# A change to a kernel

A Trainium2 kernel in raw Bass. Each change is traced through the code before it is run; then its result is given, and at the end why.

## The inputs

From the reference program:

~~~python
kernel_name = 'mk_vit_tower_cls_d2_tok_img768_r4_31c7b2'
~~~

The reference program's inputs, by name, type and shape:

~~~text
x: float32 [32, 3, 128, 128]
cls_tok: float32 [1, 1, 192]
L0_tok_a1_n1g: float32 [147]
L0_tok_a1_n1b: float32 [147]
L0_tok_a1_kqvw: float32 [147, 192]
L0_tok_a1_kqvb: float32 [192]
L0_tok_a1_projw: float32 [64, 64]
L0_tok_a1_projb: float32 [64]
L0_tok_a1_n2g: float32 [64]
L0_tok_a1_n2b: float32 [64]
L0_tok_a1_w1: float32 [64, 64]
L0_tok_a1_b1: float32 [64]
L0_tok_a1_w2: float32 [64, 64]
L0_tok_a1_b2: float32 [64]
L0_tok_a1_w: float32 [32, 64]
L0_tok_a2_n1g: float32 [576]
L0_tok_a2_n1b: float32 [576]
L0_tok_a2_kqvw: float32 [576, 192]
L0_tok_a2_kqvb: float32 [192]
L0_tok_a2_projw: float32 [64, 64]
L0_tok_a2_projb: float32 [64]
L0_tok_a2_n2g: float32 [64]
L0_tok_a2_n2b: float32 [64]
L0_tok_a2_w1: float32 [64, 64]
L0_tok_a2_b1: float32 [64]
L0_tok_a2_w2: float32 [64, 64]
L0_tok_a2_b2: float32 [64]
L0_tok_a2_w: float32 [32, 64]
L0_tok_proj_w: float32 [576, 192]
L0_tok_proj_b: float32 [192]
L0_attn_QW_w: float32 [192, 192]
L0_attn_QW_b: float32 [192]
L0_attn_KW_w: float32 [192, 192]
L0_attn_KW_b: float32 [192]
L0_attn_VW_w: float32 [192, 192]
L0_attn_VW_b: float32 [192]
L0_attn_OW_w: float32 [192, 192]
L0_attn_OW_b: float32 [192]
L0_ffn_ln1_g: float32 [192]
L0_ffn_ln1_b: float32 [192]
L0_ffn_qkv_w: float32 [576, 192]
L0_ffn_proj_w: float32 [192, 192]
L0_ffn_proj_b: float32 [192]
L0_ffn_ln2_g: float32 [192]
L0_ffn_ln2_b: float32 [192]
L0_ffn_gate_w: float32 [8, 192]
L0_ffn_gate_b: float32 [8]
L0_ffn_w1: float32 [8, 768, 192]
L0_ffn_b1: float32 [8, 768]
L0_ffn_w2: float32 [8, 192, 768]
L0_ffn_b2: float32 [8, 192]
L1_attn_A_w1: float32 [192, 384]
L1_attn_A_b1: float32 [384]
L1_attn_A_w2: float32 [384, 16]
L1_attn_A_b2: float32 [16]
L1_attn_B_w1: float32 [192, 384]
L1_attn_B_b1: float32 [384]
L1_attn_B_w2: float32 [384, 16]
L1_attn_B_b2: float32 [16]
L1_attn_C_w1: float32 [192, 384]
L1_attn_C_b1: float32 [384]
L1_attn_C_w2: float32 [384, 16]
L1_attn_C_b2: float32 [16]
L1_attn_d_w1: float32 [192, 192]
L1_attn_d_b1: float32 [192]
L1_attn_d_w2: float32 [192, 192]
L1_attn_d_b2: float32 [192]
L1_attn_D_param: float32 [192]
L1_attn_log_dt: float32 [192]
L1_ffn_Wg: float32 [8, 192]
L1_ffn_bg: float32 [8]
L1_ffn_W1: float32 [8, 469, 192]
L1_ffn_W2: float32 [8, 469, 192]
L1_ffn_W3: float32 [8, 192, 469]
~~~

## The kernel

This version passes the check below. Parts that the changes do not touch are left out, as marked.

~~~python
from contextlib import ExitStack
import concourse.bass as bass
from concourse import mybir
from concourse.alu_op_type import AluOpType as ALU
ACT = mybir.ActivationFunctionType
F32 = mybir.dt.float32
I32, U32 = mybir.dt.int32, mybir.dt.uint32
AX_X = mybir.AxisListType.X
PARTS = 128
BANK = 512
IMAGES, CHANNELS, SIDE = 32, 3, 128
EMB, FEATS = 64, 32
EPS = 1e-5
def dram(ap, offset, dims):
    return bass.AP(ap.tensor, offset, [list(d) for d in dims])
def spread(ap, axis, n):
    shape = list(ap.shape)
    return ap.unsqueeze(axis).broadcast_to(shape[:axis] + [n] + shape[axis:])
def wait(eng, sem, n):
    if not isinstance(n, int) or n > 0:
        eng.wait_ge(sem, n)
# ... lines 22 to 24 left out
    def sbuf(self, name, shape, dtype=F32):
        return self.ctx.enter_context(self.nc.sbuf_tensor(f"{self.name}_{name}", shape, dtype))
    def psum(self):
        return self.ctx.enter_context(self.nc.psum_tensor(f"{self.name}_psum", [PARTS, 8 * BANK], F32))
    def sem(self, name):
        return self.nc.alloc_semaphore(name=f"{self.name}_{name}")
# ... lines 31 to 39 left out
        self.zeros = st.sbuf("pad_zeros", [PARTS, PAD_COLS * 2])
# ... lines 41 to 77 left out
        st = Stage(nc, ctx, name)
        ps = st.psum()
        ident = st.sbuf("ident", [PARTS, PARTS])
# ... lines 81 to 91 left out
        X = [st.sbuf(f"X{p}", [PARTS, 21, 35] if first else [PARTS, 4, dim]) for p in range(2)]
# ... lines 93 to 181 left out
            def _(act):
                if first:
                    pad.inside(act, s_sent)
                    pad.edges(act)
                    pad.arrived(act)
                act.wait_ge(s_ready, 1)
                for i in range(early):
                    load(act, i, i)
            @block.gpsimd
            def _(pool):
                make_identity(nc, pool, ident, s_id)
# ... lines 193 to 251 left out
        stats = st.sbuf("stats", [PARTS, tiles, 1 if first else 2, 6])
# ... lines 253 to 274 left out
        G = st.sbuf("G", [PARTS, tiles // 2, PARTS])
# ... lines 276 to 293 left out
        def live(i):
            return 0 <= i < steps if isinstance(i, int) else True
        def schedule(eng, body):
            for t in range(6):
                body(t, t % 2)
            with eng.Fori(6, steps, 2) as t:
                body(t, 0)
                body(t + 1, 1)
            for t in range(steps, steps + 4):
                body(t, t % 2)
        block = ctx.enter_context(nc.Block())
# ... lines 305 to 326 left out
            def body(t, p):
                if live(t) and not (isinstance(t, int) and t < early):
                    load(sp, t, p)
                if isinstance(t, int) and t == 1:
                    border()
                if live(t - 4):
                    store(t - 4, p)
# ... lines 334 to 434 left out
            def finish(i, p):
                dve.wait_ge(s["m2"], i + 1)
                dve.wait_ge(s["yb"], i + 1)
                wait(dve, s["out%d" % p], twice(16 * out_dmas, i - 2, p))
                nc.vector.tensor_tensor(O[p][:].rearrange("p t e -> p (t e)"), bank(1, half), yb[:].rearrange("p t e -> p (t e)"),
                                        ALU.add).then_inc(s["fin"], 1)
# ... lines 441 to 449 left out
                    dve.sem_inc(s["gate"], 1)
# ... lines 451 to 455 left out
                    dve.sem_inc(s["gate"], 1)
# ... lines 457 to 631 left out
        st = Stage(nc, ctx, name)
        ps = st.psum()
        ident = st.sbuf("ident", [PARTS, PARTS])
# ... lines 635 to 643 left out
        X = [st.sbuf(f"X{p}", [PARTS, 21, 35]) for p in range(2)]
# ... lines 645 to 651 left out
        def copy(eng, i, p):
            eng.dma_start(dram(rows_c, i * IMG + 2 * LINE, [(SIDE, CHANNELS), (LINE, SIDE), (1, SIDE)]),
                          dram(image, i * (CHANNELS * SIDE * SIDE), [(SIDE * SIDE, CHANNELS), (SIDE, SIDE), (1, SIDE)])).then_inc(s["copied%d" % p], 16)
# ... lines 655 to 825 left out
        R = st.sbuf("R", [PARTS, tiles, SLOT])
        stats = st.sbuf("stats", [PARTS, tiles, 6])
# ... lines 828 to 847 left out
        G = st.sbuf("G", [PARTS, tiles // 2, PARTS])
# ... lines 849 to 862 left out
        def live(i):
            return 0 <= i < steps if isinstance(i, int) else True
        def schedule(eng, body, end=steps):
            for t in range(6):
                body(t, t % 2)
            with eng.Fori(6, end, 2) as t:
                body(t, 0)
                body(t + 1, 1)
            for t in range(end, steps + 4):
                body(t, t % 2)
        block = ctx.enter_context(nc.Block())
# ... lines 874 to 976 left out
            def finish(i, p):
                dve.wait_ge(s["m2"], i + 1)
                dve.wait_ge(s["yb"], i + 1)
                wait(dve, s["out%d" % p], twice(16 * OUT_DMAS, i - 2, p))
                nc.vector.tensor_tensor(O[p][:].rearrange("p t e -> p (t e)"), bank(1, half), yb[:].rearrange("p t e -> p (t e)"),
                                        ALU.add).then_inc(s["fin"], 1)
# ... lines 983 to 991 left out
                    dve.sem_inc(s["gate"], 1)
# ... lines 993 to 996 left out
                    dve.sem_inc(s["gate"], 1)
# ... lines 998 to 1157 left out
DIM, SEQ, HALF = 192, 65, 96
TOKENS = IMAGES * SEQ
TILE, NTILE = 104, 20
def project(nc, src, dst, w, b, cls):
    steps, dim, taps = IMAGES // 2, 576, 9
    ktiles = [(128 * k, 128) for k in range(4)] + [(512, 65)]
    with ExitStack() as ctx:
        st = Stage(nc, ctx, "proj")
        ps = st.psum()
        ident = st.sbuf("ident", [PARTS, PARTS])
        W = st.sbuf("W", [PARTS, 5, DIM])
        DEPTH = 4
        X = [st.sbuf(f"X{p}", [PARTS, dim + 1]) for p in range(DEPTH)]
        XT = st.sbuf("XT", [PARTS, 5, PARTS])
        O = [st.sbuf(f"O{p}", [PARTS, DIM]) for p in range(2)]
        s_w, s_id, s_ones, s_cls = st.sem("w"), st.sem("id"), st.sem("ones"), st.sem("cls")
        s_in = [st.sem(f"in{p}") for p in range(DEPTH)]
        s_out = [st.sem(f"out{p}") for p in range(2)]
        s_t, s_ts, s_t5, s_mm, s_o = st.sem("t"), st.sem("ts"), st.sem("t5"), st.sem("mm"), st.sem("o")
        block = ctx.enter_context(nc.Block())
# ... lines 1178 to 1202 left out
        def _(pool):
            make_identity(nc, pool, ident, s_id)
            for x in X:
                last = nc.gpsimd.memset(x[:, dim:], 1.0)
            last.then_inc(s_ones, 1)
# ... lines 1208 to 1229 left out
        def _(act):
            for i in range(steps):
                act.wait_ge(s_t, 5 * i + 4)
                nc.scalar.copy(XT[:, 0:4, :].rearrange("p k c -> p (k c)"), ps[:, 0:BANK]).then_inc(s_ts, 1)
        @block.vector
        def _(dve):
            for i in range(steps):
                dve.wait_ge(s_t, 5 * i + 5)
                nc.vector.tensor_copy(XT[0:EMB + 1, 4, :], ps[0:EMB + 1, BANK:BANK + PARTS]).then_inc(s_t5, 1)
                dve.wait_ge(s_mm, i + 1)
                wait(dve, s_out[i % 2], 16 * (i // 2))
                nc.vector.tensor_copy(O[i % 2][:], ps[:, (2 + i % 2) * BANK:(2 + i % 2) * BANK + DIM]).then_inc(s_o, 1)
# ... lines 1242 to 1253 left out
def attention(nc, name, src, raw, rows, known, stats, w, second):
    HG = 6
    with ExitStack() as ctx:
        st = Stage(nc, ctx, name)
        xT = st.sbuf("xT", [HALF + 1, 2, TOKENS])
        ident = st.sbuf("ident", [PARTS, PARTS])
# ... lines 1260 to 1265 left out
        with ExitStack() as ctx2:
# ... lines 1267 to 1275 left out
            COLS, NCH, WB = 416, 5, 4
# ... lines 1277 to 1394 left out
            def live(i):
                return 0 <= i < IMAGES if isinstance(i, int) else True
            def columns(i):
                return bass.ds(i * SEQ, SEQ)
# ... lines 1399 to 1497 left out
            def _(pe):
                for i in range(NTILE):
                    wait(pe, s_res, i - 7)
                    for kb in range(2):
                        last = nc.tensor.matmul(ps[0:TILE, (i % 8) * BANK:(i % 8) * BANK + DIM], oT[0:HALF + kb, kb, TILE * i:TILE * i + TILE],
                                                WT[0:HALF + kb, kb, 3, :], start=(kb == 0), stop=(kb == 1))
                    last.then_inc(s_pr, 1)
# ... lines 1505 to 1514 left out
STATE = 16
class NormedColumns:
    BANKS = 2
    PER = 4
    COPIES = 2 * (NTILE // PER)
    def __init__(self, nc, st, ps, src, rows, xT, ident, xn, affine=None, raw=None, known=None):
        self.nc, self.ps, self.src, self.rows, self.xT, self.ident, self.xn = nc, ps, src, rows, xT, ident, xn
        self.affine, self.raw, self.rounds = affine, raw, 2 if raw is not None else 1
        self.known = known
        self.stats = st.sbuf("norm_stats", [TILE, NTILE, 6]) if known is None or raw is not None else None
# ... lines 1525 to 1527 left out
        self.gb = st.sbuf("norm_gb", [HALF, 2, 2])
        self.loaded, self.gains, self.ident_done, self.consts, self.stat, self.moment, self.root, self.normed, self.in_psum, self.turned = (
            st.sem("norm_" + n) for n in ("loaded", "gains", "ident", "consts", "stat", "moment", "root", "normed", "in_psum", "turned"))
# ... lines 1531 to 1547 left out
        nc, rows, tmp = self.nc, self.rows, self.tmp
# ... lines 1549 to 1566 left out
    def turn(self, pe, then=None):
# ... lines 1568 to 1592 left out
def state_space(nc, name, rows, known, stats, gains, bandc, w):
    GROUP = 4 * SEQ
# ... lines 1595 to 1597 left out
    COLS = IMAGES * SPAN
    HCOLS = COLS // 2
    NCH = DIM // 8
    UNITS = 2 * NCH
    QUAD = 4 * SPAN
# ... lines 1603 to 1607 left out
    with ExitStack() as ctx:
        st = Stage(nc, ctx, name)
        ident = st.sbuf("ident", [PARTS, PARTS])
# ... lines 1611 to 1617 left out
        with ExitStack() as ctx2:
# ... lines 1619 to 1677 left out
            def _(pool):
# ... lines 1679 to 1682 left out
                for kb in range(2):
                    hot = EW[0:HALF, NCH // 2 * kb:NCH // 2 * (kb + 1), :].rearrange("p j (n r) -> p j n r", r=8)
                    nc.gpsimd.affine_select(out=hot, in_=hot, compare_op=ALU.not_equal, fill=-1.0, base=0,
                                            pattern=[[-8, NCH // 2], [0, STATE], [-1, 8]], channel_multiplier=1).then_inc(s_one, 1)
# ... lines 1687 to 1719 left out
            def l1(ft):
                return (PARTS * ft, PARTS) if ft < 9 else (9 * PARTS + HALF * (ft - 9), HALF)
            @block.tensor
            def _(pe):
# ... lines 1724 to 1741 left out
                for g in range(groups):
                    for ft in range(NL1):
                        c0, rows_ = l1(ft)
# ... lines 1745 to 1755 left out
            def _(act):
# ... lines 1757 to 1761 left out
                def evacuate2(g):
# ... lines 1763 to 1765 left out
                    for i, (_, slot, _) in enumerate(slots):
                        p = slice(32 * slot, 32 * slot + STATE)
                        got = ps[p, 4 * BANK:4 * BANK + GROUP].rearrange("p (i c) -> p i c", c=SEQ)
# ... lines 1769 to 1795 left out
        with ExitStack() as ctx2:
# ... lines 1797 to 1799 left out
            X = [s2.sbuf(f"X{p}", [PARTS, HCOLS]) for p in range(2)]
# ... lines 1801 to 1807 left out
            Y = [ps[:, (6 + p) * BANK:(6 + p) * BANK + QUAD] for p in range(2)]
# ... lines 1809 to 1831 left out
            def _(pool):
                pool.wait_ge(s_rep, 32)
                for n in range(UNITS):
                    _, _, cols = unit(n)
                    pool.wait_ge(s_scan, n + 1)
                    wait(pool, s_acc, n - 1)
                    nc.gpsimd.tensor_tensor(prod[n % 2][:], S[n % 2][:], crep[:, cols], ALU.mult).then_inc(s_prod, 1)
# ... lines 1839 to 1893 left out
            def _(pe):
                for i in range(NTILE):
                    wait(pe, s_res, i - 7)
                    for kb in range(2):
                        c = (i % 8) * BANK + HALF * kb
                        last = nc.tensor.transpose(ps[0:TILE, c:c + HALF], yT[:, kb, TILE * i:TILE * i + TILE], ident[0:HALF, 0:HALF])
                    last.then_inc(s_t, 1)
# ... lines 1901 to 1910 left out
EXPERTS = 8
def experts(nc, name, rows, base, h_out, known, stats, xs, ys, w, gated):
    slots = 1 if gated else 2
    ntiles = (slots * TOKENS + PARTS - 1) // PARTS + EXPERTS - 1
    ntiles += ntiles % 2
# ... lines 1916 to 1939 stand in the diff
            best = [s2.sbuf(f"best{k}", [TILE, NTILE]) for k in range(slots)]
            OH = [s2.sbuf(f"OH{k}", [TILE, NTILE, EXPERTS]) for k in range(slots)]
# ... lines 1942 to 1953 left out
            over = s2.sbuf("over", [TILE, EXPERTS, NTH])
            nt, ntin = s2.sbuf("nt", [TILE, EXPERTS]), s2.sbuf("ntin", [TILE, EXPERTS])
# ... lines 1956 to 1965 stand in the diff
            s_in = [s2.sem(f"in{p}") for p in range(2)]
            s_b, s_t, s_e, s_gate = s2.sem("b"), s2.sem("t"), s2.sem("e"), s2.sem("gate")
            whole = hidden // PARTS
# ... lines 1969 to 1992 left out
            def _(sp):
# ... lines 1994 to 1997 left out
                def body(e, p):
                    wait(sp, s_t, njobs * (e - 1))
                    sp.sem_inc(s_gate, 1)
                    for part in range(parts1):
                        frm = w["w1"][part]
                        sp.dma_start(raw1[p][:, part, 0:whole, :], dram(frm, e * (hidden * DIM), [(DIM, PARTS), (PARTS * DIM, whole), (1, DIM)])).then_inc(s_in[p], 16)
                        if left:
                            sp.dma_start(raw1[p][0:left, part, whole, :], dram(frm, e * (hidden * DIM) + whole * PARTS * DIM, [(DIM, left), (1, DIM)])).then_inc(s_in[p], 16)
                    sp.dma_start(raw2[p][:], dram(w["w2"], e * (hidden * DIM), [(hidden, HALF), (HALF * hidden, 2), (1, hidden)])).then_inc(s_in[p], 16)
                first_experts(body)
                if not gated:
# ... lines 2009 to 2025 stand in the diff
                nc.gpsimd.memset(ones[:], 1.0)
                pool.wait_ge(s_up, 1)
                nc.gpsimd.affine_select(out=upper[:], in_=upper[:], compare_op=ALU.is_gt, fill=0.0, base=0,
# ... lines 2029 to 2041 stand in the diff
                    pe.wait_ge(s_in[p], 16 * ndma * (e - p + 2) // 2 if isinstance(e, int) else (e - p) * (8 * ndma) + 16 * ndma)
                    for n, (kind, a, kb, ts) in enumerate(jobs):
# ... lines 2044 to 2049 left out
                        else:
                            c0, k = ts[0]
# ... lines 2052 to 2062 left out
                def logits(g):
# ... lines 2064 to 2068 left out
                    last.then_inc(s_lg, 1)
                norm.turn(pe, logits)
                def rank():
                    pe.wait_ge(s_oh, 1)
                    pe.wait_ge(s_up, 2)
                    pe.wait_ge(norm.turned, norm.COPIES)
                    flat = both[:].rearrange("p t e -> p (t e)")
# ... lines 2076 to 2081 stand in the diff
                def link(ins):
                    count[0] += 1
                    ins.then_inc(s_v, 1)
                    dve.wait_ge(s_v, count[0])
                dve.wait_ge(s_gt, 1)
                nc.vector.tensor_copy(GT[0:HALF, 0, :], ps[0:HALF, 0:EXPERTS])
                nc.vector.tensor_copy(GT[:, 1, :], ps[0:HALF + 1, EXPERTS:2 * EXPERTS]).then_inc(s_gts, 1)
                norm.normalise(dve)
                nc.vector.memset(chain0[:], 1.0)
                link(nc.vector.memset(start[:], 1.0))
                link(nc.vector.memset(chain0[:, :, 0:1], 0.0))
# ... lines 2093 to 2098 stand in the diff
                for k in range(slots):
                    link(nc.vector.reduce_max(best[k][:], L[:], axis=AX_X))
                    link(nc.vector.tensor_tensor(key[:], L[:], spread(best[k][:], 2, EXPERTS), ALU.is_equal))
# ... lines 2102 to 2122 left out
                link(nc.vector.tensor_tensor(place[:], spread(start[:], 1, NTILE), incl[:].rearrange("p e t -> p t e"), ALU.add))
                link(nc.vector.tensor_tensor(place[:], place[:], ps[0:TILE, BANK:BANK + NTILE * EXPERTS].rearrange("p (t e) -> p t e", e=EXPERTS), ALU.add))
# ... lines 2125 to 2136 stand in the diff
                    link(nc.vector.reciprocal(score[0][:], score[0][:]))
                    link(nc.vector.tensor_tensor(score[1][:], score[1][:], score[0][:], ALU.mult))
            @block.scalar
            def _(act):
                def body(e, p):
                    for n, (kind, a, kb, ts) in enumerate(jobs):
                        act.wait_ge(s_t, njobs * e + n + 1)
                        b = (3 + n % nbanks) * BANK
                        if kind == 1:
                            c0 = a * hidden + ts[0][0]
                            k = sum(x[1] for x in ts)
                            to = W1[0:HALF, kb, bass.ds(e, 1), c0:c0 + k].rearrange("p a c -> p (a c)")
                            nc.scalar.copy(to, ps[0:HALF, b:b + k]).then_inc(s_e, 1)
                        else:
                            k = ts[0][1]
                            to = W2[0:k, a, bass.ds(e, 1), :].rearrange("p a c -> p (a c)")
                            nc.scalar.copy(to, ps[0:k, b:b + DIM]).then_inc(s_e, 1)
                first_experts(body)
                norm.copy(act)
                other_experts(act, body)
# ... lines 2157 to 2222 stand in the diff
                        for f, (c0, k) in enumerate(fts):
# ... lines 2224 to 2355 stand in the diff
    def under(prefix, names):
        return {n: a[prefix + n] for n in names}
    xrows = scratch("xrows", [IMAGES, SIDE + 4, CHANNELS, SIDE])
    t1 = scratch("t1", [IMAGES, 33, 33, EMB])
    t2 = scratch("t2", [IMAGES, 17, 17, EMB])
# ... lines 2361 to 2368 stand in the diff
    second = {"w": {c: (a["L0_ffn_qkv_w"], DIM * i) for i, c in enumerate("qkv")}, "b": {"o": a["L0_ffn_proj_b"]},
              "lng": a["L0_ffn_ln1_g"], "lnb": a["L0_ffn_ln1_b"]}
# ... lines 2371 to 2403 left out
~~~

## The check

Each version is built for the chip and then run in the instruction-level simulator with its race detector on. The run must end, and the outputs must be finite and agree with the reference within bounds. A version can fail by a data race, a semaphore race, a deadlock, NaN or inf, wrong values, a read of memory that it has not written, or a refusal by the build. The simulator fills memory that was never written with NaN and refuses most reads of bytes that still belong to an earlier tile.

## Change 1, to the kernel above

~~~diff
--- before.py
+++ after.py
@@ -1916,24 +1916,27 @@
     hidden = 469 if gated else 768
     fts = [(c, min(PARTS, hidden - c)) for c in range(0, hidden, PARTS)]
     nft = len(fts)
-    wide = 2 * hidden if gated else hidden
-    cut = hidden if gated else hidden // 2
+    cut = hidden if gated else 384
+    direct = not gated
+    ROWS = 4096
+    XW = 2 * DIM if gated else DIM
     with ExitStack() as ctx:
         st = Stage(nc, ctx, name)
-        pos = [st.sbuf(f"pos{k}", [TILE, NTILE], U32) for k in range(slots)]
+        source = st.sbuf("source", [PARTS, ntiles], U32)
+        target = st.sbuf("target", [PARTS, ntiles], U32)
         score = [st.sbuf(f"score{k}", [TILE, NTILE]) for k in range(slots)]
         texp = st.sbuf("texp", [1, ntiles], I32)
         ident = st.sbuf("ident", [PARTS, PARTS])
-        W1 = st.sbuf("W1", [HALF + 1, 2, EXPERTS, wide])
+        W1 = st.sbuf("W1", [HALF + 1, 2, EXPERTS, 2 * cut])
         W2 = st.sbuf("W2", [PARTS, nft, EXPERTS, DIM])
         B2 = None if gated else st.sbuf("B2", [PARTS, EXPERTS, DIM])
         with ExitStack() as ctx2:
             s2 = Stage(nc, ctx2, name + "_route")
-            xT = s2.sbuf("xT", [HALF + 1, 2, TOKENS])
+            xT = s2.sbuf("xT", [TILE, 2, TOKENS])
             xn = s2.sbuf("xn", [TILE, NTILE, DIM])
             ps = s2.psum()
             norm = NormedColumns(nc, s2, ps, None, rows, xT, ident, xn, None if gated else (w["lng"], w["lnb"]), known=known)
-            zeros = s2.sbuf("zeros", [PARTS, 4 * DIM])
+            zeros = s2.sbuf("zeros", [1, XW])
             graw = s2.sbuf("graw", [EXPERTS, DIM + 1])
             GT = s2.sbuf("GT", [HALF + 1, 2, EXPERTS])
             L = s2.sbuf("L", [TILE, NTILE, EXPERTS])
@@ -1956,10 +1959,21 @@
             start = s2.sbuf("start", [TILE, EXPERTS])
             place = s2.sbuf("place", [TILE, NTILE, EXPERTS])
             pf = s2.sbuf("pf", [TILE, NTILE])
+            pos = s2.sbuf("pos", [TILE, NTILE], U32)
+            low_i, high_i = s2.sbuf("low_i", [TILE, NTILE], U32), s2.sbuf("high_i", [TILE, NTILE], U32)
+            low, high = s2.sbuf("low", [TILE, NTILE]), s2.sbuf("high", [TILE, NTILE])
+            lane_i, lane = s2.sbuf("lane_i", [TILE, PARTS], I32), s2.sbuf("lane", [TILE, PARTS])
+            tile_i, tile = s2.sbuf("tile_i", [TILE, ntiles], I32), s2.sbuf("tile", [TILE, ntiles])
+            token_i = [s2.sbuf(f"token_i{k}", [TILE, NTILE], I32) for k in range(slots)]
+            token = [s2.sbuf(f"token{k}", [TILE, NTILE]) for k in range(slots)]
+            flatT = xT[:].rearrange("p a c -> p (a c)")
+            inlane = [s2.sbuf("inlane", [TILE, NTILE, PARTS])[:], flatT[:, 0:NTILE * PARTS].rearrange("p (t l) -> p t l", l=PARTS)]
+            intile = [s2.sbuf(f"intile{k}", [TILE, NTILE, ntiles]) for k in range(slots)]
+            away = s2.sbuf("away", [PARTS, ntiles])
             tge = s2.sbuf("tge", [1, ntiles, EXPERTS])
             te = s2.sbuf("te", [1, ntiles])
-            s_g, s_fill, s_zero, s_gt, s_gts, s_lg, s_cst, s_v, s_oh, s_rank, s_pos, s_exp, s_sc, s_up = (
-                s2.sem(n) for n in ("g", "fill", "zero", "gt", "gts", "lg", "cst", "v", "oh", "rank", "pos", "exp", "sc", "up"))
+            s_g, s_keep, s_zero, s_gt, s_gts, s_lg, s_cst, s_v, s_oh, s_rank, s_slot, s_exp, s_inv, s_up = (
+                s2.sem(n) for n in ("g", "keep", "zero", "gt", "gts", "lg", "cst", "v", "oh", "rank", "slot", "exp", "inv", "up"))
             parts1 = 2 if gated else 1
             raw1 = [s2.sbuf(f"raw1{p}", [PARTS, parts1, nft, DIM]) for p in range(2)]
             raw2 = [s2.sbuf(f"raw2{p}", [HALF, 2, hidden]) for p in range(2)]
@@ -2009,17 +2023,24 @@
                     sp.dma_start(W1[HALF:HALF + 1, 1, :, :].rearrange("p e c -> p (e c)"), dram(w["b1"], 0, [(EXPERTS * hidden, 1), (1, EXPERTS * hidden)])).then_inc(s_b, 16)
                     sp.dma_start(B2[:].rearrange("p e c -> p (e c)"), dram(w["b2"], 0, [(0, PARTS), (1, EXPERTS * DIM)])).then_inc(s_b, 16)
                 sp.wait_ge(s_zero, 1)
-                for n in range(0, ntiles, 4):
-                    sp.dma_start(dram(xs, n * PARTS * DIM, [(4 * DIM, PARTS), (1, 4 * DIM)]), zeros[:]).then_inc(s_fill, 16)
+                sp.dma_start(dram(xs, 0, [(XW, 1), (1, XW)]), zeros[:]).then_inc(s_keep, 16)
+                sp.wait_ge(norm.normed, NTILE)
+                sp.dma_start(dram(xs, XW, [(XW, TILE), (TILE * XW, NTILE), (1, DIM)]), xn[:]).then_inc(s_keep, 16)
+                if gated:
+                    sp.dma_start(dram(xs, XW + DIM, [(XW, TILE), (TILE * XW, NTILE), (1, DIM)]), rows[:]).then_inc(s_keep, 16)
                 other_experts(sp, body)
                 if not gated:
                     sp.wait_ge(s_b, 32)
-                sp.wait_ge(s_fill, 16 * (ntiles // 4))
+                sp.wait_ge(s_keep, 48 if gated else 32)
             @block.gpsimd
             def _(pool):
                 norm.constants(pool)
                 nc.gpsimd.iota(order_i[:], pattern=[[-1, EXPERTS]], base=EXPERTS, channel_multiplier=0)
                 nc.gpsimd.iota(thr_i[:], pattern=[[PARTS, NTH]], base=0, channel_multiplier=0)
+                nc.gpsimd.iota(lane_i[:], pattern=[[1, PARTS]], base=0, channel_multiplier=0)
+                nc.gpsimd.iota(tile_i[:], pattern=[[1, ntiles]], base=0, channel_multiplier=0)
+                for k in range(slots):
+                    nc.gpsimd.iota(token_i[k][:], pattern=[[TILE, NTILE]], base=1 + ROWS * k, channel_multiplier=1)
                 nc.gpsimd.iota(tn_i[:], pattern=[[1, ntiles]], base=0, channel_multiplier=0).then_inc(s_cst, 1)
                 pool.wait_ge(s_cst, 1)
                 nc.gpsimd.memset(upper[:], 1.0).then_inc(s_up, 1)
@@ -2029,13 +2050,6 @@
                                         pattern=[[1, TILE]], channel_multiplier=-1).then_inc(s_up, 1)
                 nc.gpsimd.memset(zeros[:], 0.0).then_inc(s_zero, 1)
                 norm.roots(pool)
-                pool.wait_ge(s_fill, 16 * (ntiles // 4))
-                for k in range(slots):
-                    pool.wait_ge(s_pos, k + 1)
-                    for i in range(NTILE):
-                        nc.gpsimd.indirect_dma_start(out=xs, out_offset=bass.IndirectOffsetOnAxis(ap=pos[k][:, i:i + 1], axis=0),
-                                                     in_=xn[:, i, :], in_offset=None).then_inc(s_sc, 16)
-                pool.wait_ge(s_sc, 16 * NTILE * slots)
             @block.tensor
             def _(pe):
                 def body(e, p):
@@ -2076,6 +2090,12 @@
                     nc.tensor.matmul(ps[0:TILE, BANK:BANK + NTILE * EXPERTS], upper[:], flat, start=True, stop=True)
                     nc.tensor.matmul(ps[0:TILE, BANK + 256:BANK + 256 + NTILE * EXPERTS], ones[:], flat, start=True, stop=True).then_inc(s_rank, 1)
                 other_experts(pe, body, rank)
+                for k in range(slots):
+                    pe.wait_ge(s_slot, k + 1)
+                    for i in range(NTILE):
+                        last = nc.tensor.matmul(ps[:, 2 * BANK:2 * BANK + ntiles], inlane[k][:, i, :], intile[k][:, i, :],
+                                                start=(k == 0 and i == 0), stop=(k == slots - 1 and i == NTILE - 1))
+                last.then_inc(s_inv, 1)
             @block.vector
             def _(dve):
                 count = [0]
@@ -2093,6 +2113,12 @@
                 dve.wait_ge(s_cst, 1)
                 nc.vector.tensor_copy(order[:], order_i[:])
                 nc.vector.tensor_copy(thr[:], thr_i[:])
+                nc.vector.tensor_copy(lane[:], lane_i[:])
+                nc.vector.tensor_copy(tile[:], tile_i[:])
+                for k in range(slots):
+                    nc.vector.tensor_copy(token[k][:], token_i[k][:])
+                if base is not None:
+                    link(nc.vector.tensor_tensor(rows[:], rows[:], base[:], ALU.add))
                 link(nc.vector.tensor_copy(tn[:], tn_i[:]))
                 dve.wait_ge(s_lg, NTILE // norm.PER)
                 link(nc.vector.tensor_copy(L[:].rearrange("p t e -> p (t e)"), ps[0:TILE, 2 * EXPERTS:2 * EXPERTS + NTILE * EXPERTS]))
@@ -2125,12 +2151,28 @@
                 for k in range(slots):
                     link(nc.vector.tensor_tensor(key[:], place[:], OH[k][:], ALU.mult))
                     link(nc.vector.reduce_sum(pf[:], key[:], axis=AX_X))
-                    nc.vector.tensor_copy(pos[k][:], pf[:]).then_inc(s_pos, 1)
-                    dve.wait_ge(s_pos, k + 1)
+                    link(nc.vector.tensor_copy(pos[:], pf[:]))
+                    nc.vector.tensor_scalar(low_i[:], pos[:], PARTS - 1, None, ALU.bitwise_and)
+                    link(nc.vector.tensor_scalar(high_i[:], pos[:], 7, None, ALU.logical_shift_right))
+                    nc.vector.tensor_copy(low[:], low_i[:])
+                    link(nc.vector.tensor_copy(high[:], high_i[:]))
+                    link(nc.vector.tensor_tensor(intile[k][:], spread(high[:], 2, ntiles), spread(tile[:], 1, NTILE), ALU.is_equal))
+                    nc.vector.tensor_tensor(intile[k][:], intile[k][:], spread(token[k][:], 2, ntiles), ALU.mult)
+                    nc.vector.tensor_tensor(inlane[k], spread(low[:], 2, PARTS), spread(lane[:], 1, NTILE), ALU.is_equal).then_inc(s_slot, 1)
                 link(nc.vector.tensor_tensor(tge[:], spread(tn[:], 2, EXPERTS), spread(ntin[0:1, :], 1, ntiles), ALU.is_ge))
                 link(nc.vector.reduce_sum(te[:], tge[:], axis=AX_X))
                 link(nc.vector.tensor_scalar(te[:], te[:], float(EXPERTS - 1), None, ALU.min))
                 nc.vector.tensor_copy(texp[:], te[:])
+                dve.wait_ge(s_inv, 1)
+                got = ps[:, 2 * BANK:2 * BANK + ntiles]
+                if gated:
+                    nc.vector.tensor_copy(source[:], got)
+                    link(nc.vector.tensor_scalar(away[:], got, 0.0, float(ROWS), ALU.is_equal, ALU.mult))
+                    link(nc.vector.tensor_tensor(away[:], away[:], got, ALU.add))
+                    nc.vector.tensor_scalar(target[:], away[:], -1.0, None, ALU.add)
+                else:
+                    link(nc.vector.tensor_copy(target[:], got))
+                    nc.vector.tensor_scalar(source[:], target[:], ROWS - 1, None, ALU.bitwise_and)
                 if slots == 2:
                     dve.wait_ge(s_exp, 1)
                     link(nc.vector.tensor_scalar(score[0][:], score[1][:], 1.0, None, ALU.add))
@@ -2157,66 +2199,134 @@
                 if slots == 2:
                     act.wait_ge(s_rank, 1)
                     act.wait_ge(s_oh, 1)
-                    act.wait_ge(s_pos, 1)
+                    act.wait_ge(s_slot, 1)
                     nc.scalar.activation(score[1][:], score[1][:], ACT.Exp).then_inc(s_exp, 1)
         with ExitStack() as ctx2:
             s2 = Stage(nc, ctx2, name + "_tiles")
             ps = s2.psum()
-            X = [s2.sbuf(f"X{p}", [PARTS, DIM]) for p in range(2)]
-            XT = s2.sbuf("XT", [HALF + 1, 2, PARTS])
-            G = s2.sbuf("G", [PARTS, hidden])
+            RING = 4
+            X = [s2.sbuf(f"X{p}", [PARTS, XW]) for p in range(RING)]
+            XT = [s2.sbuf(f"XT{p}", [HALF + 1, 2, PARTS]) for p in range(2)]
+            GT = [s2.sbuf(f"GT{p}", [PARTS, nft, PARTS]) for p in range(2)]
+            mine = [s2.sbuf(f"mine{p}", [HALF + 1, 2, hidden]) for p in range(RING)] if direct else None
+            G = None if direct else s2.sbuf("G", [PARTS, hidden])
             act_out = s2.sbuf("act_out", [PARTS, hidden]) if gated else G
-            GT = s2.sbuf("GT", [PARTS, nft, PARTS])
             Y = [s2.sbuf(f"Y{p}", [PARTS, DIM]) for p in range(2)]
             gb = s2.sbuf("gb", [HALF, 2, 2])
-            s_in = [s2.sem(f"in{p}") for p in range(2)]
+            s_in = [s2.sem(f"in{p}") for p in range(RING)]
+            s_mine = [s2.sem(f"mine{p}") for p in range(RING)]
             s_out = [s2.sem(f"out{p}") for p in range(2)]
-            s_gb, s_xt, s_xts, s_l1, s_g1, s_g2, s_gt, s_gts, s_l2, s_y, s_gate = (
-                s2.sem(n) for n in ("gb", "xt", "xts", "l1", "g1", "g2", "gt", "gts", "l2", "y", "gate"))
+            s_gb, s_xt, s_xts, s_l1, s_g1, s_g2, s_gt, s_gts, s_l2, s_y = (
+                s2.sem(n) for n in ("gb", "xt", "xts", "l1", "g1", "g2", "gt", "gts", "l2", "y"))
             s_g = s_g2 if gated else s_g1
             gper = 1 if gated else 2
+            def turned(kb):
+                return ps[0:HALF, PARTS * kb:PARTS * kb + PARTS]
+            def across(f, n):
+                return ps[:, BANK + PARTS * f:BANK + PARTS * (f + n)]
+            def hid(c):
+                return ps[:, (3 + c) * BANK:(3 + c) * BANK + cut]
+            def hidT(p, f, n):
+                c = (1 + 2 * p) * BANK + PARTS * f
+                return ps[:, c:c + PARTS * n]
+            def made(p):
+                return ps[:, (5 + p) * BANK:(5 + p) * BANK + DIM]
             def live(i):
                 return 0 <= i < ntiles if isinstance(i, int) else True
             def schedule(eng, body):
-                for t in range(4):
-                    body(t, t % 2)
-                with eng.Fori(4, ntiles - 1, 2) as t:
-                    body(t, 0)
-                    body(t + 1, 1)
-                body(ntiles, 0)
-                body(ntiles + 1, 1)
-            def paired(each, i, p):
-                return each * (i - p + 2) // 2 if isinstance(i, int) else (i - p) * (each // 2) + each
+                for t in range(RING):
+                    body(t, t)
+                with eng.Fori(RING, ntiles - RING + 1, RING) as t:
+                    for n in range(RING):
+                        body(t + n, n)
+                for t in range(ntiles, ntiles + 2):
+                    body(t, t % RING)
+            def landed(t, n):
+                return 16 * (t // RING + 1) if isinstance(t, int) else (t - n) * (16 // RING) + 16
+            def expert(eng, i):
+                return eng.value_load(texp[0:1, i:i + 1] if isinstance(i, int) else texp[0:1, bass.ds(i, 1)], min_val=0, max_val=EXPERTS - 1)
             block = ctx2.enter_context(nc.Block())
-            @block.sync
-            def _(sp):
-                if not gated:
+            if not gated:
+                @block.sync
+                def _(sp):
                     with nc.allow_non_contiguous_dma(reason="columns of the norm's gain and bias"):
                         for n, m in enumerate(("lng", "lnb")):
                             for kb in range(2):
                                 sp.dma_start(gb[:, n, kb:kb + 1], dram(w[m], HALF * kb, [(1, HALF), (1, 1)])).then_inc(s_gb, 16)
-                def body(t, p):
-                    if live(t):
-                        wait(sp, s_xt, t - 1)
-                        sp.sem_inc(s_gate, 1)
-                        sp.dma_start(X[p][:], dram(xs, t * (PARTS * DIM), [(DIM, PARTS), (1, DIM)])).then_inc(s_in[p], 16)
-                    if live(t - 2):
-                        sp.wait_ge(s_y, t - 1)
-                        sp.sem_inc(s_gate, 1)
-                        sp.dma_start(dram(ys, (t - 2) * (PARTS * DIM), [(DIM, PARTS), (1, DIM)]), Y[p][:]).then_inc(s_out[p], 16)
-                schedule(sp, body)
+                    def body(t, n):
+                        if live(t):
+                            wait(sp, s_l1, 2 * (t - RING + 1))
+                            e = expert(sp, t)
+                            sp.dma_start(mine[n][0:HALF, :, :], W1[0:HALF, :, bass.ds(e, 1), :].rearrange("p k a c -> p k (a c)")).then_inc(s_mine[n], 16)
+                            sp.dma_start(mine[n][HALF:HALF + 1, 1, :], W1[HALF:HALF + 1, 1, bass.ds(e, 1), :].rearrange("p a c -> p (a c)")).then_inc(s_mine[n], 16)
+                    if direct:
+                        schedule(sp, body)
+            @block.gpsimd
+            def _(pool):
+                def gather(t):
+                    if t < ntiles:
+                        wait(pool, s_y if gated else s_xt, t - RING + 1)
+                        nc.gpsimd.indirect_dma_start(out=X[t % RING][:], out_offset=None, in_=dram(xs, 0, [(XW, TOKENS + 1), (1, XW)]),
+                                                     in_offset=bass.IndirectOffsetOnAxis(ap=source[:, t:t + 1], axis=0)).then_inc(s_in[t % RING], 16)
+                def scatter(t):
+                    pool.wait_ge(s_y, t + 1)
+                    wait(pool, s_out[(t - 1) % 2], 16 * ((t + 1) // 2))
+                    if gated:
+                        nc.gpsimd.indirect_dma_start(out=h_out, out_offset=bass.IndirectOffsetOnAxis(ap=target[:, t:t + 1], axis=0),
+                                                     in_=Y[t % 2][:], in_offset=None, bounds_check=TOKENS - 1, oob_is_err=False).then_inc(s_out[t % 2], 16)
+                    else:
+                        nc.gpsimd.indirect_dma_start(out=dram(ys, 0, [(DIM, ROWS + TOKENS + 1), (1, DIM)]),
+                                                     out_offset=bass.IndirectOffsetOnAxis(ap=target[:, t:t + 1], axis=0),
+                                                     in_=Y[t % 2][:], in_offset=None).then_inc(s_out[t % 2], 16)
+                for t in range(RING - 1):
+                    gather(t)
+                for t in range(ntiles):
+                    gather(t + RING - 1)
+                    scatter(t)
                 for p in range(2):
-                    sp.wait_ge(s_out[p], 16 * ntiles // 2)
+                    pool.wait_ge(s_out[p], 16 * ntiles // 2)
             @block.tensor
             def _(pe):
-                def body(t, p):
+                def turn(t, n):
+                    pe.wait_ge(s_in[n], landed(t, n))
+                    wait(pe, s_xts, t)
+                    for kb in range(2):
+                        last = nc.tensor.transpose(turned(kb), X[n][:, HALF * kb:HALF * kb + HALF], ident[:])
+                    last.then_inc(s_xt, 1)
+                def second(k, p):
+                    e = expert(pe, k)
+                    if direct:
+                        pe.wait_ge(s_g1, 2 * k + 2)
+                    else:
+                        pe.wait_ge(s_gts, 2 * k + 2)
+                    wait(pe, s_y, k - 1)
+                    for f, (c0, w_) in enumerate(fts):
+                        last = nc.tensor.matmul(made(p), GT[p][0:w_, f, :], W2[0:w_, f, bass.ds(e, 1), :].rearrange("p a c -> p (a c)"),
+                                                start=(f == 0), stop=(f == nft - 1))
+                    last.then_inc(s_l2, 1)
+                def body_direct(t, n):
+                    p = n % 2
+                    m, k = t - 1, t - 2
+                    if live(t):
+                        turn(t, n)
+                    if live(m):
+                        q = (n - 1) % RING
+                        pe.wait_ge(s_mine[q], 2 * landed(m, q))
+                        pe.wait_ge(s_xts, m + 1)
+                        wait(pe, s_g1, 2 * (m - 1))
+                        for f in range(nft):
+                            for kb in range(2):
+                                last = nc.tensor.matmul(hidT(1 - p, f, 1), mine[q][0:HALF + kb, kb, PARTS * f:PARTS * f + PARTS],
+                                                        XT[1 - p][0:HALF + kb, kb, :], start=(kb == 0), stop=(kb == 1))
+                            if f in (3, nft - 1):
+                                last.then_inc(s_l1, 1)
+                    if live(k):
+                        second(k, p)
+                def body_turned(t, n):
+                    p = n % 2
                     m = t - 1
                     if live(t):
-                        pe.wait_ge(s_in[p], paired(16, t, p))
-                        wait(pe, s_xts, t)
-                        for kb in range(2):
-                            last = nc.tensor.transpose(ps[0:HALF, PARTS * kb:PARTS * kb + PARTS], X[p][:, HALF * kb:HALF * kb + HALF], ident[:])
-                        last.then_inc(s_xt, 1)
+                        turn(t, n)
                     if live(m):
                         pe.wait_ge(s_g, gper * t)
                         wait(pe, s_gts, 2 * m)
@@ -2224,132 +2334,123 @@
                             last = nc.tensor.transpose(ps[0:k, BANK + PARTS * f:BANK + PARTS * f + PARTS], G[:, c0:c0 + k], ident[:])
                         last.then_inc(s_gt, 1)
                     if live(t):
-                        e = pe.value_load(texp[0:1, t:t + 1] if isinstance(t, int) else texp[0:1, bass.ds(t, 1)], min_val=0, max_val=EXPERTS - 1)
+                        e = expert(pe, t)
                         pe.wait_ge(s_xts, t + 1)
-                        wait(pe, s_g1, 2 // (1 if not gated else 2) * t)
+                        wait(pe, s_g1, t if gated else 2 * t)
                         if gated:
                             wait(pe, s_g2, t)
                         for c in range(2):
                             for kb in range(2):
                                 k = HALF if kb == 0 or gated else HALF + 1
-                                last = nc.tensor.matmul(ps[:, (3 + c) * BANK:(3 + c) * BANK + cut], XT[0:k, kb, :],
-                                                        W1[0:k, kb, bass.ds(e, 1), cut * c:cut * c + cut].rearrange("p a c -> p (a c)"),
+                                last = nc.tensor.matmul(hid(c), XT[p][0:k, kb, :], W1[0:k, kb, bass.ds(e, 1), cut * c:cut * c + cut].rearrange("p a c -> p (a c)"),
                                                         start=(kb == 0), stop=(kb == 1))
                             last.then_inc(s_l1, 1)
                     if live(m):
-                        e = pe.value_load(texp[0:1, m:m + 1] if isinstance(m, int) else texp[0:1, bass.ds(m, 1)], min_val=0, max_val=EXPERTS - 1)
-                        pe.wait_ge(s_gts, 2 * t)
-                        wait(pe, s_y, m)
-                        out = ps[:, 5 * BANK:5 * BANK + DIM]
-                        for f, (c0, k) in enumerate(fts):
-                            last = nc.tensor.matmul(out, GT[0:k, f, :], W2[0:k, f, bass.ds(e, 1), :].rearrange("p a c -> p (a c)"),
-                                                    start=(f == 0), stop=(f == nft - 1))
-                        last.then_inc(s_l2, 1)
-                schedule(pe, body)
+                        second(m, 1 - p)
+                schedule(pe, body_direct if direct else body_turned)
             @block.scalar
             def _(act):
                 if not gated:
                     act.wait_ge(s_gb, 64)
-                def body(t, p):
+                def body_direct(t, n):
+                    p = n % 2
                     m = t - 1
                     if live(m):
+                        wait(act, s_l2, m - 1)
+                        for c, (f, w_) in enumerate(((0, 4), (4, nft - 4))):
+                            act.wait_ge(s_l1, 2 * m + c + 1)
+                            nc.scalar.activation(GT[1 - p][:, f:f + w_, :].rearrange("p f c -> p (f c)"), hidT(1 - p, f, w_), ACT.Gelu).then_inc(s_g1, 1)
+                def body_turned(t, n):
+                    p = n % 2
+                    m = t - 1
+                    if live(m) and nft > 4:
                         act.wait_ge(s_gt, t)
-                        wait(act, s_l2, m)
-                        if nft > 4:
-                            nc.scalar.copy(GT[:, 4:, :].rearrange("p f c -> p (f c)"), ps[:, 2 * BANK:2 * BANK + PARTS * (nft - 4)]).then_inc(s_gts, 1)
+                        wait(act, s_l2, m - 1)
+                        nc.scalar.copy(GT[1 - p][:, 4:, :].rearrange("p f c -> p (f c)"), across(4, nft - 4)).then_inc(s_gts, 1)
                     if live(t):
-                        for c in range(2 if not gated else 1):
+                        for c in range(1 if gated else 2):
                             act.wait_ge(s_l1, 2 * t + c + 1)
                             if c == 0:
-                                wait(act, s_gt if not gated else s_g2, t)
-                            nc.scalar.activation(act_out[:, cut * c:cut * c + cut], ps[:, (3 + c) * BANK:(3 + c) * BANK + cut],
-                                                 ACT.Silu if gated else ACT.Gelu).then_inc(s_g1, 1)
-                schedule(act, body)
+                                wait(act, s_g2 if gated else s_gt, t)
+                            nc.scalar.activation(act_out[:, cut * c:cut * c + cut], hid(c), ACT.Silu if gated else ACT.Gelu).then_inc(s_g1, 1)
+                schedule(act, body_direct if direct else body_turned)
             @block.vector
             def _(dve):
                 if not gated:
-                    nc.vector.memset(XT[HALF:HALF + 1, :, :], 1.0)
+                    for p in range(2):
+                        nc.vector.memset(XT[p][HALF:HALF + 1, :, :], 1.0)
                     dve.wait_ge(s_gb, 64)
-                def body(t, p):
-                    m, n = t - 1, t - 2
-                    if live(n) and not gated:
-                        e = dve.value_load(texp[0:1, n:n + 1] if isinstance(n, int) else texp[0:1, bass.ds(n, 1)], min_val=0, max_val=EXPERTS - 1)
+                def columns(t, p):
+                    dve.wait_ge(s_xt, t + 1)
+                    wait(dve, s_l1, 2 * (t - 1))
+                    for kb in range(2):
+                        if gated:
+                            last = nc.vector.tensor_copy(XT[p][0:HALF, kb, :], turned(kb))
+                        else:
+                            last = nc.vector.tensor_scalar(XT[p][0:HALF, kb, :], turned(kb), gb[:, 0, kb:kb + 1], gb[:, 1, kb:kb + 1], ALU.mult, ALU.add)
+                    last.then_inc(s_xts, 1)
+                def finish(k, n):
+                    p = n % 2
+                    if not gated:
+                        e = expert(dve, k)
+                    dve.wait_ge(s_l2, k + 1)
+                    if not isinstance(k, int) or k >= 2:
+                        dve.wait_ge(s_out[p], 16 * (k // 2) if isinstance(k, int) else (k - p) * 8)
+                    if gated:
+                        nc.vector.tensor_tensor(Y[p][:], made(p), X[n][:, DIM:2 * DIM], ALU.add).then_inc(s_y, 1)
+                    else:
+                        nc.vector.tensor_tensor(Y[p][:], made(p), B2[:, bass.ds(e, 1), :].rearrange("p a c -> p (a c)"), ALU.add).then_inc(s_y, 1)
+                def body(t, n):
+                    p = n % 2
+                    m, k = t - 1, t - 2
                     if live(t):
-                        dve.wait_ge(s_xt, t + 1)
-                        wait(dve, s_l1, 2 * t)
-                        for kb in range(2):
-                            got = ps[0:HALF, PARTS * kb:PARTS * kb + PARTS]
-                            if gated:
-                                last = nc.vector.tensor_copy(XT[0:HALF, kb, :], got)
-                            else:
-                                last = nc.vector.tensor_scalar(XT[0:HALF, kb, :], got, gb[:, 0, kb:kb + 1], gb[:, 1, kb:kb + 1], ALU.mult, ALU.add)
-                        last.then_inc(s_xts, 1)
-                    if live(m):
+                        columns(t, p)
+                    if live(m) and not direct:
                         dve.wait_ge(s_gt, t)
-                        wait(dve, s_l2, m)
+                        wait(dve, s_l2, m - 1)
                         if gated:
-                            nc.vector.tensor_copy(GT[:, 0:3, :].rearrange("p f c -> p (f c)"), ps[:, BANK:BANK + 3 * PARTS]).then_inc(s_gts, 1)
-                            k = fts[3][1]
-                            nc.vector.tensor_copy(GT[0:k, 3, :], ps[0:k, BANK + 3 * PARTS:BANK + 4 * PARTS]).then_inc(s_gts, 1)
+                            nc.vector.tensor_copy(GT[1 - p][:, 0:3, :].rearrange("p f c -> p (f c)"), across(0, 3)).then_inc(s_gts, 1)
+                            w_ = fts[3][1]
+                            nc.vector.tensor_copy(GT[1 - p][0:w_, 3, :], ps[0:w_, BANK + 3 * PARTS:BANK + 4 * PARTS]).then_inc(s_gts, 1)
                         else:
-                            nc.vector.tensor_copy(GT[:, 0:4, :].rearrange("p f c -> p (f c)"), ps[:, BANK:BANK + 4 * PARTS]).then_inc(s_gts, 1)
-                    if live(n):
-                        dve.wait_ge(s_l2, n + 1)
-                        if not isinstance(n, int) or n >= 2:
-                            dve.wait_ge(s_out[p], paired(16, n - 2, p))
-                        y = ps[:, 5 * BANK:5 * BANK + DIM]
-                        if gated:
-                            nc.vector.tensor_copy(Y[p][:], y).then_inc(s_y, 1)
-                        else:
-                            nc.vector.tensor_tensor(Y[p][:], y, B2[:, bass.ds(e, 1), :].rearrange("p a c -> p (a c)"), ALU.add).then_inc(s_y, 1)
+                            nc.vector.tensor_copy(GT[1 - p][:, 0:4, :].rearrange("p f c -> p (f c)"), across(0, 4)).then_inc(s_gts, 1)
+                    if live(k):
+                        finish(k, (n - 2) % RING)
                     if live(t) and gated:
                         dve.wait_ge(s_l1, 2 * t + 2)
                         dve.wait_ge(s_g1, t + 1)
                         wait(dve, s_gt, t)
-                        nc.vector.tensor_tensor(G[:], act_out[:], ps[:, 4 * BANK:4 * BANK + cut], ALU.mult).then_inc(s_g2, 1)
+                        nc.vector.tensor_tensor(G[:], act_out[:], hid(1), ALU.mult).then_inc(s_g2, 1)
                 schedule(dve, body)
+        if gated:
+            return
         with ExitStack() as ctx2:
             s2 = Stage(nc, ctx2, name + "_sum")
             Yg = [s2.sbuf(f"Y{k}", [TILE, NTILE, DIM]) for k in range(slots)]
-            s_ga = [[s2.sem(f"ga{k}{i}") for i in range(5)] for k in range(slots)]
-            s_v, s_base, s_out = s2.sem("v"), s2.sem("base"), s2.sem("out")
-            per = NTILE // 5
+            PIECES = 5
+            per = NTILE // PIECES
+            s_ga = [[s2.sem(f"ga{k}{i}") for i in range(PIECES)] for k in range(slots)]
+            s_v = s2.sem("v")
             block = ctx2.enter_context(nc.Block())
             @block.sync
             def _(sp):
-                if h_out is not None:
-                    for q in range(5):
-                        sp.wait_ge(s_v, slots * per * (q + 1))
-                        sp.dma_start(dram(h_out, q * per * TILE * DIM, [(DIM, TILE), (TILE * DIM, per), (1, DIM)]), rows[:, per * q:per * q + per, :]).then_inc(s_out, 16)
-                    sp.wait_ge(s_out, 80)
-            @block.gpsimd
-            def _(pool):
-                for i in range(NTILE):
+                for q in range(PIECES):
                     for k in range(slots):
-                        nc.gpsimd.indirect_dma_start(out=Yg[k][:, i, :], out_offset=None, in_=dram(ys, 0, [(DIM, ntiles * PARTS), (1, DIM)]),
-                                                     in_offset=bass.IndirectOffsetOnAxis(ap=pos[k][:, i:i + 1], axis=0)).then_inc(s_ga[k][i // per], 16)
+                        sp.dma_start(Yg[k][:, per * q:per * q + per, :],
+                                     dram(ys, (ROWS * k + 1 + TILE * per * q) * DIM, [(DIM, TILE), (TILE * DIM, per), (1, DIM)])).then_inc(s_ga[k][q], 16)
             @block.vector
             def _(dve):
-                if base is not None:
-                    for i in range(NTILE):
-                        nc.vector.tensor_tensor(rows[:, i, :], rows[:, i, :], base[:, i, :], ALU.add).then_inc(s_base, 1)
-                    dve.wait_ge(s_base, NTILE)
                 n = 0
-                for q in range(5):
+                for q in range(PIECES):
                     for k in range(slots):
-                        dve.wait_ge(s_ga[k][q], 16 * per)
+                        dve.wait_ge(s_ga[k][q], 16)
                         wait(dve, s_v, n)
                         for i in range(per * q, per * q + per):
-                            if slots == 1:
-                                ins = nc.vector.tensor_tensor(rows[:, i, :], rows[:, i, :], Yg[k][:, i, :], ALU.add)
-                            else:
-                                ins = nc.vector.scalar_tensor_tensor(rows[:, i, :], Yg[k][:, i, :], score[k][:, i:i + 1], rows[:, i, :], ALU.mult, ALU.add)
-                            ins.then_inc(s_v, 1)
+                            nc.vector.scalar_tensor_tensor(rows[:, i, :], Yg[k][:, i, :], score[k][:, i:i + 1], rows[:, i, :], ALU.mult, ALU.add).then_inc(s_v, 1)
                             n += 1
-                    if stats is not None:
-                        dve.wait_ge(s_v, n)
-                        for i in range(per * q, per * q + per):
-                            nc.vector.bn_stats(stats[:, i, :], rows[:, i, :])
+                    dve.wait_ge(s_v, n)
+                    for i in range(per * q, per * q + per):
+                        nc.vector.bn_stats(stats[:, i, :], rows[:, i, :])
 def tower(nc, a, out):
     def scratch(name, shape):
         return nc.dram_tensor(name, shape, F32, kind="Internal").ap()
@@ -2361,8 +2462,8 @@
     h0 = scratch("h0", [TOKENS, DIM])
     gains = scratch("gains", [DIM, IMAGES * (SEQ + 1)])
     bandc = scratch("bandc", [2 * STATE, IMAGES * (SEQ + 1)])
-    xs = scratch("xs", [5120, DIM])
-    ys = scratch("ys", [5120, DIM])
+    xs = scratch("xs", [TOKENS + 1, 2 * DIM])
+    ys = scratch("ys", [8192, DIM])
     performer_names = ("n1g", "n1b", "kqvw", "kqvb", "projw", "projb", "n2g", "n2b", "w1", "b1", "w2", "b2", "w")
     ssm_names = [m + s for m in "ABCd" for s in ("_w1", "_b1", "_w2", "_b2")] + ["D_param", "log_dt"]
     first = {"w": {c: (a["L0_attn_" + c.upper() + "W_w"], 0) for c in "qkvo"}, "b": {c: a["L0_attn_" + c.upper() + "W_b"] for c in "qkvo"}}
~~~

### Trace

1. Hunks in order.
- Sizes: `cut` 469 or 384, `direct`, `ROWS` 4096, `XW`; `pos[k]` gives way to `source`, `target` [128, ntiles]; `W1` last dim `2 * cut`.
- Route buffers: `xT` grows to 104 partitions, `zeros` [1, XW]; new `pos`, `low`, `high`, `lane`, `tile`, `token`, `inlane` (the second aliases `xT`), `intile`, `away`; semaphores `s_keep`, `s_slot`, `s_inv`.
- SP: zero row 0 of `xs`, then `xn` and (gated) `rows` into `xs`.
- Pool: new iotas; scatter removed with its waits on `s_fill`, `s_pos`, `s_sc`.
- PE: matmuls into bank 2, `s_slot`, `s_inv`.
- DVE: copies, `rows += base` moved here; `intile`, `inlane`, `source`, `target`.
- ACT: `s_pos` becomes `s_slot`.
- Tiles stage: ring of 4, gather and scatter on Pool, `mine` copies on SP, doubled `XT`, `GT`, banks 0 to 6.
- Sum stage: ungated only, plain loads. `xs`, `ys` resized.

2. Counts. TOKENS = 2080. Gated: (2080+127)//128 = 17, +7 = 24, nft 4. Ungated: 4287//128 = 33, +7 = 40, nft 6. Both are multiples of RING, so `Fori(4, 21, 4)` ends on tile 23 and `Fori(4, 37, 4)` on tile 39. `flatT` holds 4160 columns against 20·128 = 2560. `ys` rows reach 4096+2080 = 6176 < 8192.

3. Route space, ungated, per partition. `W1` 49152, `W2` 36864, `B2` 6144, `xT` 16640, `xn` 15360, `raw1` 2·4608, `raw2` 2·6144, new `inlane` 10240, `intile` 6400, less 2304 from `zeros`. About 161 KiB plus `rows` and unseen tensors; the total cannot be formed.

4. Is the moved `rows += base` ordered against the SP read of `rows`? SP waits `norm.normed >= NTILE`, then issues `dma_start(dram(xs, XW + DIM, ...), rows[:])` when gated. DVE runs `norm.normalise(dve)`, the memsets, `dve.wait_ge(s_cst, 1)`, the copies, then `link(nc.vector.tensor_tensor(rows[:], rows[:], base[:], ALU.add))`. The add follows `normed` on DVE, the DMA follows `normed` on SP, and neither waits on `s_v` or `s_keep` for the other. It is a race if the gated call passes a `base`. The calls of `experts` are left out, so this stays open. For an ungated call the add only overwrites what `normalise` read earlier on the same engine, behind two links.

5. DVE slot loop, k = 0. `pos` is linked before `low_i` and `high_i` read it. `low_i` has no link of its own, but the next instruction, `high_i`, is linked before `tensor_copy(low[:], low_i[:])`; `low` is covered likewise by the link on `high`. `intile` is_equal is linked before the multiply in place. The multiply carries no increment; `inlane[k]` follows and raises `s_slot`, which PE waits for. This is the pattern of an increment on the last of several instructions of one engine, as on `GT` with `s_gts`; it depends on in-order completion, and the Trainium skill (PSUM — Partial Sum Buffer) calls the VectorE queue strict FIFO. For k = 1, `key`, `pf`, `pos` are rewritten behind links. `inlane[1]` overwrites `xT`: its readers, the logits matmuls, are covered by `dve.wait_ge(s_lg, ...)`, and `rank` waits `norm.turned` before `s_rank`.

6. Bank 2. The matmul is [104,128]ᵀ·[104,ntiles], one group, `start` on the first only. The weight jobs use banks from 3, `rank` bank 1, logits bank 0. The banks of `norm.turn` are left out; `BANKS = 2`. PE reaches these matmuls after `other_experts`; DVE raises what those jobs and `rank` visibly need (`norm.normed`, `s_oh`) before `s_slot`. Each slot receives one token value, exact in fp32; empty slots sum to 0.

7. `source` and `target`. Gated: `away` = 4096·(got==0) + got, `target` = away − 1: token index, or 4095, beyond `bounds_check=TOKENS - 1` and skipped. `source` 0 reads the zero row, XW wide. Ungated: `target` = got, `source` = got & 4095: 4097+j gives 1+j. Each instruction has at most one PSUM tensor input. `s_keep` counts 16+16(+16) match 32 and 48.

8. ACT Exp. `s_slot >= 1` replaces `s_pos >= 1` and fires later on the same engine, so the order is kept.

9. SP `mine` loop. `wait(sp, s_l1, 2 * (t - RING + 1))`: t = 4 waits 2, tile 0's layer-one matmuls done, and slot 0 is free. Two DMAs give 32 per round; `2 * landed(m, q)`: m = 0 gives 32; m = t−1 with t = 4, q = 3: (3−3)·4+16 = 16, doubled 32; t = 8 gives 64. Correct. The old loop put `sp.sem_inc(s_gate, 1)` between wait and DMA; here `expert(sp, t)` stands between them. `mine[n][96, 0, :]` is unwritten and unread, since kb = 0 takes 96 rows.

10. Direct PSUM banks. `hidT(p)`: p = 0 covers banks 1 and 2, p = 1 banks 3 and 4; `made` banks 5, 6. For tile m, `s_l1` rises at f = 3 (bank 1 full); ACT reads that bank while PE writes f = 4, 5 in the next bank. Rewrite of `hidT` for m = 2 waits `s_g1 >= 2`, tile 0's two activations. `GT[1-p]` for m = 2 waits `s_l2 >= 1`. `made(p)` for k = 2 waits `s_y >= 1`. `XT[p]` for t = 2 waits `s_l1 >= 2`. Bank 0 waits `s_xts >= t`. All close.

11. Pool, ungated. `gather(4)` waits `s_xt >= 1`. `scatter(0)` needs `s_y >= 1`, from `finish(0)` in DVE body 2, behind PE body 2, which needs gathers 0 to 2, already issued; gather 3 precedes it. `scatter(1)` needs body 3 only. `scatter(t)` waits the previous scatter: t = 1 waits `s_out[0] >= 16`, t = 2 `s_out[1] >= 16`, t = 3 `s_out[0] >= 32`. Empty slots all scatter to `ys` row 0 inside one DMA; the Trainium skill (DMA: Bandwidth & Descriptors) warns that one duplicate's data lands, and row 0 is never read. Whether the simulator reports this, the skill does not say.

12. Pool, gated. Loop t = 1 runs `gather(4)`, waiting `s_y >= 1`, after `scatter(0)` waited the same. `finish(0)` sits in DVE body 2, after `columns(2)` and the `GT` copy of tile 1; PE body 1 supplied `s_l2 = 1`. t = 2: `gather(5)` waits `s_y >= 2`, from DVE body 3, needing gather 3 only. No cycle. PE transposes into bank 1 wait `s_gts >= 2m`. DVE reads banks 0, 1, 5/6, 4 while ACT reads bank 3; PE's rewrite of 3 and 4 waits `s_g1`, `s_g2 >= t`.

13. `finish`. `n = (n-2) % 4`, p = k % 2; k = 2 waits `(2−0)·8` = 16, scatter 0; k = 3 waits 16 on `s_out[1]`; k = 39: 16·19 = 304, scatters 1 to 37. Final waits 16·ntiles//2 match.

14. Sum stage. Rows 1+4096k+520q onward are written by the scatters, every token once per slot, and Pool waited both `s_out`. The gated path returns without `stats` and without updating SBUF `rows`; it relies on `h_out` being given, which the unseen call decides.

15. Weighing. The tiles-stage counts close. The one unclosed pair on printed lines is step 4, the DVE write of `rows` against the SP read, live only if gated and `base` coincide; the new sum stage dropped `h_out` and the old code guarded `base`, `h_out`, `stats` separately, which suggests calls with different arguments but does not settle it. Duplicate scatter rows and space are lesser risks. No fault is certain on the printed lines. The riskiest new access that closes is the gather into `X[t % RING]`, closed by `wait(pool, s_y if gated else s_xt, t - RING + 1)`. The forecast is a pass, with a data race as the likeliest failure.

Verdict before the run: it passes the check (chance of passing: 57 in 100).

### Result

The version passed the check. It also gave the right result on a Trainium2 chip.

## Why change 1 passed

A near version failed with a data race:

~~~text
RaceCondition: Single-core race (core 0)
WRITE(ys) without proper synchronization with prior op WRITE(ys) that updates moe_tiles_out0 to 48, but this WRITE only waited on moe_tiles_out0 >= 32 since its last clear or decrement (88 increments before that are not counted). Both are SDMA packets (numbered per (queue, engine) ring, over the whole run, in the order their producers registered them): prior is packets on SWDGE queue 0 (qPoolDynamic) engines 11,12,13,14,15 (#12 on engine 0); current is packets on SWDGE queue 0 (qPoolDynamic) engines 9,10,11,12,13,14,15 (#14 on engine 0): the two DMAs spray these bytes over their engines differ [cut]
[cut]
~~~

From that version to this one:

~~~diff
--- before.py
+++ after.py
@@ -2271,4 +2271,5 @@
                 def scatter(t):
                     pool.wait_ge(s_y, t + 1)
+                    wait(pool, s_out[(t - 1) % 2], 16 * ((t + 1) // 2))
                     if gated:
                         nc.gpsimd.indirect_dma_start(out=h_out, out_offset=bass.IndirectOffsetOnAxis(ap=target[:, t:t + 1], axis=0),
~~~

The weak place is `scatter` in the ungated tiles stage. An empty slot sums to 0 in bank 2, and `tensor_copy(target[:], got)` keeps that 0, so every tile with empty slots writes `ys` row 0. Neighbouring scatters use different `Y` buffers and semaphores, and `finish` waits only for the scatter two tiles back.

The line that orders them is `wait(pool, s_out[(t - 1) % 2], 16 * ((t + 1) // 2))`: each scatter is issued only after the previous one has landed.

The near version lacks it. `moe_tiles_out0` reaches 48 with the third even scatter, t = 4. The later write is likely t = 5. Through `s_y >= 6` it inherits only the wait of `finish(4)`, (4 − 0)·8 = 32, the value in the message. The added line gives 16·(6 // 2) = 48. The message names `ys` but not the row, so row 0 is inferred.

The rule is in the Trainium skill (DMA: Bandwidth & Descriptors), and the message shows it for this pair: a shared queue does not order two DMAs that write the same bytes; a wait on the first one's completion semaphore does. The sum stage reads from row 1 upward, so the race likely spoils only unread bytes on a chip (not run).

The trace in hindsight. Step 11 came closest: it counted the scatter waits correctly (16, 16, 32) and saw empty slots meet on row 0, but only "inside one DMA". It never tied the wait to the same row across scatters, and step 15 named the gather as riskiest.

False: step 14, "520q"; `TILE * per` is 104·4 = 416. Step 3, "About 161 KiB"; the listed buffers add to 162304 bytes, 158.5 KiB, and to 160000 bytes, about 156 KiB, once its 2304 for `zeros` is taken off.

Steps 4, 6 and 14 rested on left-out lines. The pass settles space, shows that the duplicates within one scatter are not reported, and shows no race on `rows`, likely because the gated call has no `base`.

To carry over. When a change sends the padding slots of an indirect scatter to one shared dummy row, check that each scatter waits for the previous scatter's completion semaphore; the wait that frees the source buffer two tiles back does not order neighbours.
